# A change to a kernel

A Trainium2 kernel in raw Bass. Each change is traced through the code before it is run; then its result is given, and at the end why.

## The inputs

The reference program's inputs, by name, type and shape:

~~~text
L0_attn_x: float32 [8, 256, 128]
L0_attn_Wqkv: float32 [128, 384]
L0_attn_bqkv: float32 [384]
L0_attn_Wout: float32 [128, 128]
L0_attn_bout: float32 [128]
L0_attn_omega: float32 [2, 16, 8, 32]
L0_attn_quad_nodes: float32 [2]
L0_attn_quad_weights: float32 [2]
L0_ffn_wqkv: float32 [2, 128, 1536]
L0_ffn_q_scale: float32 [2, 64]
L0_ffn_k_scale: float32 [2, 64]
L0_ffn_wo: float32 [2, 512, 128]
L0_ffn_ln_g: float32 [2, 128]
L0_ffn_ln_b: float32 [2, 128]
L0_ffn_w1: float32 [2, 128, 682]
L0_ffn_b1: float32 [2, 682]
L0_ffn_w2: float32 [2, 341, 128]
L0_ffn_b2: float32 [2, 128]
~~~

## The kernel

This version passes the check below. Parts that the changes do not touch are left out, as marked.

~~~python
from contextlib import ExitStack
import concourse.bass as bass
import numpy as np
from concourse import mybir
P = 128
F32 = mybir.dt.float32
BF16 = mybir.dt.bfloat16
ALU = mybir.AluOpType
ACT = mybir.ActivationFunctionType
AXX = mybir.AxisListType.X
BATCH, SEQ, CH = 8, 256, 128
TILES = BATCH * SEQ // P
UPS = SEQ // P
DEPTH = 2
A_HEADS, A_DIM, A_M, A_R = 16, 8, 32, 2
A_FEAT = A_R * A_M
PAIRS = A_HEADS // 2
GROUPS = 2
GH = A_HEADS // GROUPS
GROWS = GH * A_DIM + GH
CLIP = 20.0
HEADS, DIM, WIN = 8, 64, 64
INNER = HEADS * DIM
HP = HEADS // 2
QK_SCALE = -8.0
KEYS = 2 * WIN
VCOL = DIM + 1
MASKED = 1e30
HID = CH * 4 * 2 // 3
HCH = -(-HID // P)
HLAST = HID - (HCH - 1) * P
EPS = 1e-5
def shape_constants():
    half = np.arange(0, DIM, 2, dtype=np.float32)
    inv_freq = (np.float32(1.0) / np.float32(10000.0) ** (half / np.float32(DIM))).astype(np.float32)
    t = np.arange(SEQ, dtype=np.float32)
    freqs = t[:, None] * inv_freq[None, :]
    base = ((half + np.float32(0.4 * DIM)) / np.float32(1.4 * DIM)).astype(np.float32)
    power = (t - SEQ // 2) / np.float32(WIN // 2)
    scale = base[None, :] ** power[:, None]
    cos, sin = np.cos(freqs), np.sin(freqs)
    cos, sin = np.concatenate([cos, cos], 1), np.concatenate([-sin, sin], 1)
# ... lines 43 to 45 left out
    rot = rot.reshape(2, UPS, P, 2, DIM).transpose(0, 2, 1, 3, 4).astype(np.float32)
    q = np.arange(WIN)[:, None] + WIN
    k = np.arange(KEYS)[None, :]
    seen = (k <= q) & (q <= k + WIN)
    mask = np.where(seen, 0.0, MASKED)
    first = np.where(seen & (k >= WIN), 0.0, MASKED)
    masks = np.stack([np.concatenate([first, mask]), np.concatenate([mask, mask])], 1)
    s = np.arange(P)
    causal = (s[:, None] <= s[None, :]).astype(np.float32)
    owner = (s[:, None] // A_DIM == np.arange(A_HEADS)[None, :]).astype(np.float32)
    node = ((s[:, None] // A_M) % A_R == np.arange(A_R)[None, :]).astype(np.float32)
# ... lines 57 to 61 left out
def build(nc, x, Wqkv, bqkv, Wout, bout, omega, nodes, weights, wqkv, q_scale, k_scale, wo, ln_g, ln_b,
          w1, b1, w2, b2, c_rot_cos, c_rot_sin, c_masks, c_ident, c_causal, c_owner, c_node, out):
    with ExitStack() as ctx:
        def sb(name, shape, dt=F32):
            return ctx.enter_context(nc.sbuf_tensor(name, shape, dt))
        def sem(name):
            return ctx.enter_context(nc.semaphore(name))
        x1 = sb("x1", [P, TILES, CH])
        xc = sb("xc", [P, TILES, CH])
        ident = sb("ident", [P, P])
# ... lines 72 to 83 left out
        omega_rows = sb("omega_rows", [P, A_R, A_M])
        omega_pad = sb("omega_pad", [P, A_HEADS, A_FEAT])
        quad = sb("quad", [P, 2, A_R])
        quad_t = sb("quad_t", [P, 8, A_R])
# ... lines 88 to 93 left out
        x_rstd = sb("x_rstd", [P, TILES])
        st6 = sb("st6", [P, 2, UPS, 6])
        st2 = sb("st2", [P, 2, UPS, 2])
        rstd = sb("rstd", [P, 2, UPS])
        a_ss = sb("a_ss", [P, UPS * 2 * A_HEADS])
        a_rn = sb("a_rn", [P, UPS * 2 * A_HEADS])
        xn = sb("xn", [P, UPS, CH])
        xnT = sb("xnT", [P, SEQ])
        a_qkv = sb("a_qkv", [P, UPS, 3 * CH])
        a_sq = sb("a_sq", [P, UPS, 2 * CH])
        a_qkn = sb("a_qkn", [P, UPS, 2 * CH])
        a_qkT = sb("a_qkT", [P, 2, SEQ])
        a_exp = sb("a_exp", [P, 2, 2, SEQ])
        a_qf = sb("a_qf", [P, 2, SEQ])
        a_kz = sb("a_kz", [P, 2, 2, SEQ])
        a_S = sb("a_S", [P, 2, SEQ + P])
        a_vz = sb("a_vz", [P, UPS, GROUPS, GH * (GROWS + A_DIM)])
        a_oT = sb("a_oT", [GROWS, GROUPS, SEQ])
        a_den = sb("a_den", [P, 2, UPS * GROUPS * GH])
        a_o = sb("a_o", [P, UPS, CH])
        a_oT2 = sb("a_oT2", [P, SEQ])
        a_y = sb("a_y", [P, UPS, CH])
        b_wqkv = sb("b_wqkv", [P, 3 * INNER])
        b_wo = sb("b_wo", [P, HP, CH])
        qk_scale = sb("qk_scale", [P, 2, DIM])
        t_cos = sb("t_cos", [P, UPS, 2, DIM])
        t_sin = sb("t_sin", [P, UPS, 2, DIM])
        hT = sb("hT", [P, WIN + SEQ + 1])
        b_x = sb("b_x", [P, CH])
        b_sq = sb("b_sq", [P, 2 * INNER])
        b_ss = sb("b_ss", [P, 2 * HEADS])
        b_rn = sb("b_rn", [P, 2 * HEADS])
        b_qk_rot = sb("b_qk_rot", [P, 2 * INNER])
        b_ra = sb("b_ra", [P, 2 * INNER])
# ... lines 128 to 155 left out
        wide = [ctx.enter_context(nc.psum_tensor(f"wide{i}", [P, 1024], F32)) for i in range(3)]
        bank = [ctx.enter_context(nc.psum_tensor(f"bank{i}", [P, 512], F32)) for i in range(2)]
# ... lines 158 to 162 left out
        zeroed = sem("zeroed")
# ... lines 164 to 179 left out
        den_ready = sem("den_ready")
# ... lines 181 to 187 left out
        vz_ready = sem("vz_ready")
        aqkn_ready = sem("aqkn_ready")
        aqkT_ps = sem("aqkT_ps")
        aqkT_sb = sem("aqkT_sb")
# ... lines 192 to 194 left out
        aS_ps = sem("aS_ps")
        aS_diag = sem("aS_diag")
        aS_off = sem("aS_off")
        av_done = sem("av_done")
        aoT_sb = sem("aoT_sb")
        ao_ps = sem("ao_ps")
        ao_ready = sem("ao_ready")
# ... lines 202 to 252 left out
        CONST_LOADS = 15
        ATTN_LOADS = 4
        FFN_LOADS = 13
        TABLE_OPS = 3 * UPS
        STEPS_B = TILES
        STEPS_C = BATCH
        block = ctx.enter_context(nc.Block())
        def xt(buf, b, u=0, n=1):
            return buf[:, bass.ds(b * UPS + u, n), :]
        def flat(t):
            return t.rearrange("p a c -> p (a c)")
        def one(buf, b, u):
            return flat(xt(buf, b, u))
        @block.sync
        def _(sp):
            xv = x.rearrange("b (u p) c -> p (b u) c", p=P)
            for part in range(4):
                lo = part * TILES // 4
                sp.dma_start(x1[:, lo:lo + TILES // 4, :], xv[:, lo:lo + TILES // 4, :]).then_inc(x_loaded, 16)
            for dst, src in ((ident, c_ident), (causal, c_causal), (owner, c_owner), (node_sel, c_node),
                             (rot_cos, c_rot_cos), (rot_sin, c_rot_sin), (masks_f, c_masks),
                             (a_wqkv, Wqkv), (a_wout, Wout)):
                sp.dma_start(dst[:], src).then_inc(const_loaded, 16)
            sp.dma_start(a_bqkv[:], bqkv.partition_broadcast(P)).then_inc(const_loaded, 16)
            sp.dma_start(a_bout[:], bout.partition_broadcast(P)).then_inc(const_loaded, 16)
            for r in range(A_R):
                sp.dma_start(omega_rows[:, r, :], omega[r].rearrange("h d m -> (h d) m")).then_inc(const_loaded, 16)
            sp.dma_start(quad[:, 0, :], nodes.partition_broadcast(P)).then_inc(const_loaded, 16)
            sp.dma_start(quad[:, 1, :], weights.partition_broadcast(P)).then_inc(const_loaded, 16)
            for l in range(DEPTH):
                if l:
                    sp.wait_ge(wo_ps, l * STEPS_B)
                    sp.wait_ge(tables_ready, l * TABLE_OPS)
                sp.dma_start(b_wqkv[:], wqkv[l]).then_inc(attn_w_loaded, 16)
                sp.dma_start(b_wo[:], wo[l].rearrange("(k p) n -> p k n", p=P)).then_inc(attn_w_loaded, 16)
                sp.dma_start(qk_scale[:, 0, :], q_scale[l].partition_broadcast(P)).then_inc(attn_w_loaded, 16)
                sp.dma_start(qk_scale[:, 1, :], k_scale[l].partition_broadcast(P)).then_inc(attn_w_loaded, 16)
                if l:
                    sp.wait_ge(xc_ready, (l + 1) * STEPS_C)
                    sp.wait_ge(fhnT_sb, l * STEPS_C)
                    sp.wait_ge(gelu_sb, l * STEPS_C)
                    sp.wait_ge(xb_ready, l * STEPS_C)
                else:
                    sp.wait_ge(zeroed, 7)
                for g in range(2):
                    sp.dma_start(c_w1[:, g, 0:HID], w1[l][:, g * HID:(g + 1) * HID]).then_inc(ffn_w_loaded, 16)
                    for c in range(HCH):
                        n = P if c < HCH - 1 else HLAST
                        at = g * HID + c * P
                        sp.dma_start(c_b1[0:n, g, c:c + 1], b1[l][at:at + n].unsqueeze(1)).then_inc(ffn_w_loaded, 16)
                sp.dma_start(c_w2[:, 0:HCH - 1, :],
                             w2[l][0:(HCH - 1) * P].rearrange("(k p) n -> p k n", p=P)).then_inc(ffn_w_loaded, 16)
                sp.dma_start(c_w2[0:HLAST, HCH - 1, :], w2[l][(HCH - 1) * P:HID]).then_inc(ffn_w_loaded, 16)
                sp.dma_start(c_b2[:], b2[l].partition_broadcast(P)).then_inc(ffn_w_loaded, 16)
                sp.dma_start(c_lg[:], ln_g[l].unsqueeze(1)).then_inc(ffn_w_loaded, 16)
                sp.dma_start(c_lb[:], ln_b[l].unsqueeze(1)).then_inc(ffn_w_loaded, 16)
            ov = out.rearrange("b (u p) c -> p (b u) c", p=P)
            for part in range(4):
                lo = part * TILES // 4
                sp.wait_ge(f_ready, part + 1)
                sp.dma_start(ov[:, lo:lo + TILES // 4, :], f_y[:, lo:lo + TILES // 4, :]).then_inc(out_stored, 16)
            sp.wait_ge(out_stored, 4 * 16)
        ZEROED = 7
        SET = UPS * GROUPS + 5
        @block.gpsimd
        def _(pool):
            G = nc.gpsimd
            for buf in (c_w1, c_w2, c_b1, a_kz, a_vz, hT, b_kz):
                G.memset(buf[:], 0.0).then_inc(zeroed, 1)
            pool.wait_ge(zeroed, ZEROED)
            for u in range(UPS):
                for g in range(GROUPS):
                    first = GH * A_DIM
                    G.memset(a_vz[:, u, g, first:first + (GH - 1) * (GROWS + 1) + 1:GROWS + 1],
                             1.0).then_inc(zeroed, 1)
            G.memset(b_v[:], 1.0).then_inc(zeroed, 1)
            G.memset(power[:, 0:1], -0.5).then_inc(zeroed, 1)
            G.memset(power[:, 1:2], 0.5).then_inc(zeroed, 1)
            G.memset(power[:, 2:3], EPS).then_inc(zeroed, 1)
            G.memset(power[:, 3:4], 0.0).then_inc(zeroed, 1)
            pool.wait_ge(zeroed, ZEROED + SET)
            def inverse_root(out, x):
                shape = list(out.shape)
                G.tensor_tensor(x, x, power[:, 2:3].broadcast_to(shape), ALU.add)
                pool.drain()
                return G.tensor_tensor(out, x, power[:, 0:1].broadcast_to(shape), ALU.pow)
            def copied(out, x, b):
                if isinstance(b, int):
                    return G.tensor_tensor(out, x, power[:, 3:4].unsqueeze(2).broadcast_to(list(out.shape)), ALU.add)
                return G.tensor_copy(out, x)
            def inverse_norm(out, x):
                G.tensor_tensor(out, x, power[:, 0:1].broadcast_to(list(out.shape)), ALU.pow)
                pool.drain()
                return G.tensor_scalar(out, out, 1e12, None, ALU.min)
            pool.wait_ge(root_in, 1)
            G.tensor_tensor(quad_t[:, 4], quad_t[:, 3], power[:, 1:2].broadcast_to([P, A_R]),
                            ALU.pow).then_inc(root_ready, 1)
            def a_rstds(i, g):
                pool.wait_ge(a_var[i], g + 1)
                inverse_root(rstd[:, i], st2[:, i, :, 1]).then_inc(a_rstd[i], 1)
            def a_head_norms(g):
                pool.wait_ge(a_ss_ready, g + 1)
                inverse_norm(a_rn[:], a_ss[:]).then_inc(a_rn_ready, 1)
            def a_step(g, front, back, back2):
                if back2:
                    a_rstds(1, g - 2)
                if front:
                    a_head_norms(g + 1)
                if back:
                    a_rstds(0, g - 1)
            for i, tiles in enumerate((slice(0, UPS), slice(UPS, TILES))):
# ... lines 364 to 374 left out
            with pool.Fori(0, DEPTH) as l:
# ... lines 376 to 378 left out
                for u in range(UPS):
                    G.tensor_tensor(t_cos[:, u], rot_cos[:, u], qk_scale[:], ALU.mult).then_inc(tables_ready, 1)
                    for half in range(2):
                        here = slice(half * DIM // 2, (half + 1) * DIM // 2)
                        there = slice((1 - half) * DIM // 2, (2 - half) * DIM // 2)
                        G.tensor_tensor(t_sin[:, u, :, here], rot_sin[:, u, :, here],
                                        qk_scale[:, :, there], ALU.mult).then_inc(tables_ready, 1)
                def taken(m, b, u):
                    pool.wait_ge(hT_ps, m)
                    copied(b_x[:].unsqueeze(1), xt(xc, b, u), b).then_inc(bx_ready, 1)
                def head_norms(m):
                    pool.wait_ge(b_ss_ready, m + 1)
                    inverse_norm(b_rn[:], b_ss[:]).then_inc(b_rn_ready, 1)
# ... lines 392 to 401 left out
                def stream_out(b):
                    copied(c_x[:], xt(xc, b, 0, UPS), b).then_inc(cx_ready, 1)
                    pool.drain()
                    G.tensor_tensor(xt(xc, b, 0, UPS), c_x[:], c_b2[:].unsqueeze(1).broadcast_to([P, UPS, CH]),
                                    ALU.add).then_inc(xb_ready, 1)
                def rstds(m):
                    pool.wait_ge(c_var, m + 1)
                    inverse_root(c_rstd[:], c_st2[:, :, 1]).then_inc(c_rstd_ready, 1)
                def c_read(m):
                    pool.wait_ge(fT_ps, m)
                    pool.wait_ge(xb_ready, m)
# ... lines 413 to 432 left out
        def _(act):
            def copy(dst, src):
                return nc.scalar.activation(dst, src, ACT.Copy)
            def same(dst, src):
                return nc.scalar.activation(dst, src, ACT.Identity)
# ... lines 438 to 441 left out
            def a_front1(g):
                act.wait_ge(xnT_ps, g + 1)
                copy(xnT[:], bank[0][:, 0:SEQ]).then_inc(xnT_sb, 1)
            def a_front2(g):
                act.wait_ge(aqkv_sb, (g + 1) * UPS)
                nc.scalar.activation(a_sq[:], a_qkv[:, :, 0:2 * CH], ACT.Square).then_inc(asq_sb, 1)
            def a_front3(g):
                act.wait_ge(aqkT_ps, g + 1)
                copy(a_qkT[:], bank[0][:].rearrange("p (a t) -> p a t", a=2)).then_inc(aqkT_sb, 1)
            def a_pair_exp(g, p):
                act.wait_ge(feat_ps, g * PAIRS + p + 1)
                at = p % 2 * 512
                nc.scalar.activation(a_exp[:, p % 2], wide[0][:, at:at + 512].rearrange("p (a t) -> p a t", a=2),
                                     ACT.Exp, bias=feat_bias[:, 0:1]).then_inc(feat_exp, 1)
            def a_pair_off(g, p):
                act.wait_ge(aS_ps, g * PAIRS + p + 1)
                copy(a_S[:, :, SEQ:SEQ + P],
                     wide[1][:, 512:512 + SEQ].rearrange("p (h t) -> p h t", t=P)).then_inc(aS_off, 1)
            def a_values(g):
                for u in range(UPS):
                    copy(a_vz[:, u].rearrange("p g (h c) -> p g h c", c=GROWS + A_DIM)[:, :, :, 0:A_DIM],
                         a_qkv[:, u, 2 * CH:3 * CH].rearrange("p (g h d) -> p g h d", g=GROUPS, d=A_DIM)
                         ).then_inc(vz_ready, 1)
            def a_step(g, front, pairs, back):
                for k in range(PAIRS):
                    if pairs:
                        a_pair_exp(g, k)
                    if k == 3 and front:
                        a_front2(g + 1)
                    if k == 0 and back or k > 0 and pairs:
                        a_pair_off(g, k - 1)
                    if k == 0 and front:
                        a_front1(g + 1)
                    if k == 1 and back:
                        act.wait_ge(av_done, g)
                        if pairs:
                            a_values(g)
                        copy(a_oT[:],
                             wide[2][0:GROWS].rearrange("p (g c) -> p g c", c=512)[:, :, 0:SEQ]).then_inc(aoT_sb, 1)
                    if k == 5 and back:
                        act.wait_ge(ao2_ps, g)
                        copy(a_oT2[:], bank[1][:, 0:SEQ]).then_inc(ao2_sb, 1)
                if front:
                    a_front3(g + 1)
            a_front1(0)
            a_front2(0)
            a_front3(0)
            act.wait_ge(zeroed, ZEROED + SET)
            act.wait_ge(prep_done, 1)
            a_values(0)
            a_step(0, True, True, False)
            with act.Fori(1, BATCH - 1) as g:
                a_step(g, True, True, True)
            a_step(BATCH - 1, False, True, True)
            a_step(BATCH, False, False, True)
            with act.Fori(0, DEPTH) as l:
                def b_shifted(m, u):
                    act.wait_ge(hT_ps, m + 1)
                    at = WIN + u * P
                    copy(hT[0:64, at:at + P], bank[0][0:64, 0:P]).then_inc(hT_sb, 1)
                    copy(hT[64:P, at + 1:at + 1 + P], bank[0][64:P, 0:P]).then_inc(hT_sb, 1)
                def b_squares(m):
                    for a in range(2):
                        here = slice(a * INNER, (a + 1) * INNER)
                        act.wait_ge(qk_ps, m * 2 + 1 + a)
                        nc.scalar.activation(b_sq[:, here], wide[1][:, here], ACT.Square).then_inc(sq_sb, 1)
                def b_values(m, u):
                    act.wait_ge(v_ps, m + 1)
                    copy(b_v[:, u, :, :, 0:DIM],
                         wide[2][:].rearrange("p (w h d) -> p w h d", w=2, h=HEADS)).then_inc(v_sb, 1)
                def b_queries_keys(m, u):
                    act.wait_ge(qkT_ps, m + 1)
                    each = wide[2][:].rearrange("p (a k t) -> p a k t", a=2, t=P)
                    copy(b_qT[:], each[:, 0]).then_inc(qT_sb, 1)
                    at = WIN + u * P
                    for hh in range(2):
                        rows = slice(64 * hh, 64 * hh + 64)
                        copy(b_kz[rows, :, hh, at:at + P], each[rows, 1]).then_inc(kz_sb, 1)
                def b_exp(m, half):
                    if half == 0:
                        act.wait_ge(mx_ready, m + 1)
                    for h in range(half * HEADS // 2, (half + 1) * HEADS // 2):
                        last = nc.scalar.activation(b_p[:, h], wide[0][:, h * KEYS:(h + 1) * KEYS], ACT.Exp,
                                                    bias=b_mx[:, h:h + 1], scale=-1.0)
                    last.then_inc(p_exp, 1)
                def b_step(m, u, ahead1, ahead2):
# ... lines 528 to 540 left out
                    act.wait_ge(oT_ps, m + 1)
                    copy(b_oT[:], bank[0][:].rearrange("p (k t) -> p k t", t=P)).then_inc(oT_sb, 1)
                m0 = l * STEPS_B
                b_shifted(m0, 0)
# ... lines 545 to 554 left out
                def c_shifted(m):
                    act.wait_ge(fT_ps, m + 1)
                    same(hT[0:64, WIN:WIN + SEQ], wide[2][0:64, 512:512 + SEQ]).then_inc(fT_sb, 1)
                    same(hT[64:P, WIN + 1:WIN + 1 + SEQ], wide[2][64:P, 512:512 + SEQ]).then_inc(fT_sb, 1)
                def c_gelus(m, first):
                    act.wait_ge(w1_gate_ps, m + 1)
                    if not first:
                        act.wait_ge(act_ready, m * HCH)
                    for c in range(HCH):
                        last = nc.scalar.activation(c_gelu[:, c], wide[1][:, c * SEQ:(c + 1) * SEQ], ACT.Gelu,
                                                    bias=c_b1[:, 1, c:c + 1])
                    last.then_inc(gelu_sb, 1)
                def c_affine(m):
                    act.wait_ge(fhnT_ps, m + 1)
                    nc.scalar.activation(c_hT[:], bank[0][:, 0:SEQ], ACT.Identity, bias=c_lb[:],
                                         scale=c_lg[:]).then_inc(fhnT_sb, 1)
                def c_step(m, ahead, first=False):
                    if ahead >= 3:
                        c_shifted(m + 3)
                    if ahead >= 1:
                        c_gelus(m + 1, first)
                    if ahead >= 2:
                        c_affine(m + 2)
# ... lines 578 to 588 left out
        def _(dve):
            V = nc.vector
            def mult(out, a, b):
                return V.tensor_tensor(out, a, b, ALU.mult)
            def stats(tiles, st6, st2, own=True):
                if own:
                    dve.drain()
                for i, t in enumerate(tiles):
                    V.bn_stats(st6[:, i], t)
                dve.drain()
                for i in range(len(tiles)):
                    last = V.bn_aggr(st2[:, i], st6[:, i])
                return last
            def normalised(out, t, i, st2, rstd):
                return V.tensor_scalar(out, t, st2[:, i, 0:1], rstd[:, i:i + 1], ALU.subtract, ALU.mult)
            def then(ins):
                ins.then_inc(prep_dve, 1)
                prep_count[0] += 1
                dve.wait_ge(prep_dve, prep_count[0])
            prep_count = [0]
            dve.wait_ge(const_loaded, CONST_LOADS * 16)
            V.tensor_scalar(quad_t[:, 0], quad[:, 1], 1.0 / A_M, 2.0 ** -63, ALU.mult, ALU.max).then_inc(quad_logs_in, 1)
            V.tensor_copy(masks[:], masks_f[:].unsqueeze(2).broadcast_to([P, 2, 4, KEYS])).then_inc(masks_ready, 1)
            V.tensor_copy(ident_bf[:], ident[:]).then_inc(masks_ready, 1)
            then(V.tensor_scalar(quad_t[:, 2], quad[:, 1], 0.0, None, ALU.is_gt))
            V.tensor_scalar(quad_t[:, 3], quad[:, 0], 0.0, 2.0, ALU.max, ALU.mult).then_inc(root_in, 1)
            dve.wait_ge(root_ready, 1)
            then(mult(omega_rows[:], omega_rows[:], quad_t[:, 4].unsqueeze(2).broadcast_to([P, A_R, A_M])))
# ... lines 617 to 625 left out
            then(V.tensor_scalar(quad_t[:, 7, 0:1], feat_bias[:, 1:2], -CLIP, None, ALU.add))
            V.tensor_scalar(quad_t[:, 7, 1:2], feat_bias[:, 1:2], CLIP, None, ALU.add).then_inc(feat_bias_ready, 1)
            then(mult(feat_sel[:, 0], quad_t[:, 2], node_sel[:]))
            then(V.tensor_reduce(out=feat_sel[:, 1, 0:1], in_=feat_sel[:, 0], axis=AXX, op=ALU.add))
            dve.wait_ge(feat_ends_exp, 1)
            then(mult(feat_ends[:], feat_ends[:], feat_sel[:, 1, 0:1].broadcast_to([P, 2])))
            V.tensor_copy(quad_t[:, 5], quad_t[:, 4]).then_inc(prep_done, 1)
            def a_front1(g):
                for u in range(UPS):
                    at = bass.ds(g * UPS + u, 1)
                    V.tensor_scalar(xn[:, u], one(x1, g, u), x_st2[:, at, 0], x_rstd[:, at],
                                    ALU.subtract, ALU.mult).then_inc(xn_ready, 1)
            def a_front2(g):
                dve.wait_ge(aqkv_ps, g + 1)
                for u in range(UPS):
                    V.tensor_tensor(a_qkv[:, u], bank[u][:, 0:3 * CH], a_bqkv[:], ALU.add).then_inc(aqkv_sb, 1)
            def a_front3(g):
                dve.wait_ge(asq_sb, g + 1)
                V.tensor_reduce(out=a_ss[:], in_=a_sq[:].rearrange("p u (h d) -> p (u h) d", d=A_DIM),
                                axis=AXX, op=ALU.add).then_inc(a_ss_ready, 1)
            def a_front3b(g):
                dve.wait_ge(a_rn_ready, g + 1)
                dve.wait_ge(aqkv_sb, (g + 1) * UPS)
                for u in range(UPS):
                    r = a_rn[:, u * 2 * A_HEADS:(u + 1) * 2 * A_HEADS].unsqueeze(2)
                    mult(a_qkn[:, u].rearrange("p (h d) -> p h d", d=A_DIM),
                         a_qkv[:, u, 0:2 * CH].rearrange("p (h d) -> p h d", d=A_DIM),
                         r.broadcast_to([P, 2 * A_HEADS, A_DIM])).then_inc(aqkn_ready, 1)
            def a_pair_clip(g, p):
                dve.wait_ge(feat_exp, g * PAIRS + p + 1)
                V.tensor_scalar(a_qf[:, p % 2], a_exp[:, p % 2, 0], feat_ends[:, 0:1], feat_ends[:, 1:2],
                                ALU.max, ALU.min).then_inc(feat_clip, 1)
                for hh in range(2):
                    rows = slice(64 * hh, 64 * hh + 64)
                    V.tensor_scalar(a_kz[rows, p % 2, hh], a_exp[rows, p % 2, 1], feat_ends[rows, 0:1],
                                    feat_ends[rows, 1:2], ALU.max, ALU.min).then_inc(feat_clip, 1)
            def a_pair_diag(g, p):
                dve.wait_ge(aS_ps, g * PAIRS + p + 1)
                mult(a_S[:, :, 0:SEQ].rearrange("p h (a t) -> p h a t", t=P),
                     wide[1][:, 0:512].rearrange("p (h a t) -> p h a t", h=2, t=P),
                     causal[:].unsqueeze(1).unsqueeze(1).broadcast_to([P, 2, 2, P])).then_inc(aS_diag, 1)
            def a_outputs(g):
                dve.wait_ge(ao_ps, g + 1)
                o_v = bank[1][:, 0:UPS * GROUPS * GROWS].rearrange("p (a c) -> p a c", c=GROWS)
                V.tensor_scalar(a_den[:, 0].rearrange("p (a h) -> p a h", h=GH), o_v[:, :, GH * A_DIM:GROWS],
                                1e-6, None, ALU.max).then_inc(den_ready, 1)
                dve.wait_ge(den_ready, g * 2 + 1)
                V.reciprocal(a_den[:, 1], a_den[:, 0]).then_inc(den_ready, 1)
                dve.wait_ge(den_ready, g * 2 + 2)
                mult(a_o[:].rearrange("p u (g h d) -> p (u g) h d", g=GROUPS, d=A_DIM),
                     o_v[:, :, 0:GH * A_DIM].rearrange("p a (h d) -> p a h d", d=A_DIM),
                     a_den[:, 1].rearrange("p (a h) -> p a h", h=GH).unsqueeze(3)
                     .broadcast_to([P, UPS * GROUPS, GH, A_DIM])).then_inc(ao_ready, 1)
            def a_projected(g):
                dve.wait_ge(ay_ps, g + 1)
                V.tensor_tensor(a_y[:], bank[1][:, 0:SEQ].rearrange("p (u c) -> p u c", u=UPS),
                                a_bout[:].unsqueeze(1).broadcast_to([P, UPS, CH]), ALU.add)
                stats([a_y[:, u] for u in range(UPS)], st6[:, 0], st2[:, 0]).then_inc(a_var[0], 1)
            def a_residual(g):
                dve.wait_ge(a_rstd[0], g + 1)
                for u in range(UPS):
                    normalised(a_y[:, u], a_y[:, u], u, st2[:, 0], rstd[:, 0])
                dve.drain()
                V.tensor_tensor(xt(x1, g, 0, UPS), xt(x1, g, 0, UPS), a_y[:], ALU.add)
                stats([one(x1, g, u) for u in range(UPS)], st6[:, 1], st2[:, 1]).then_inc(a_var[1], 1)
            def a_input2(g):
                dve.wait_ge(a_rstd[1], g + 1)
                for u in range(UPS):
                    ins = normalised(one(xc, g, u), one(x1, g, u), u, st2[:, 1], rstd[:, 1])
                ins.then_inc(xc_ready, 1)
            def a_step(g, front, pairs, back, back2):
                for k in range(PAIRS):
                    if pairs:
                        a_pair_clip(g, k)
                    if k == PAIRS - 1 and front:
                        a_front3b(g + 1)
                    if k == 0 and back or k > 0 and pairs:
                        a_pair_diag(g, k - 1)
                    if k == 0 and front:
                        a_front1(g + 1)
                    if k == 0 and back2:
                        a_residual(g - 2)
                    if k == 2 and front:
                        a_front2(g + 1)
                    if k == 2 and back2:
                        a_input2(g - 2)
                    if k == 3 and front:
                        a_front3(g + 1)
                    if k == 3 and back:
                        a_outputs(g - 1)
                    if k == 6 and back:
                        a_projected(g - 1)
# ... lines 718 to 734 left out
            with dve.Fori(0, DEPTH) as l:
                each = "p (a h d) -> p a h d"
                halves = "p (a h b d) -> p a h b d"
                def b_cosine(m, u):
                    for a in range(2):
                        dve.wait_ge(sq_sb, m * 2 + 1 + a)
                        here = slice(a * INNER, (a + 1) * INNER)
                        mult(b_ra[:, here].rearrange("p (h d) -> p h d", d=DIM),
                             wide[1][:, here].rearrange("p (h d) -> p h d", d=DIM),
                             t_cos[:, u, a].unsqueeze(1).broadcast_to([P, HEADS, DIM])).then_inc(rot_a, 1)
                def b_sine(m, u):
                    src = wide[1][:].rearrange(halves, a=2, h=HEADS, b=2)
                    dst = b_rb[:].rearrange(halves, a=2, h=HEADS, b=2)
                    for half in range(2):
                        sin = t_sin[:, u, :, half * DIM // 2:(half + 1) * DIM // 2]
                        mult(dst[:, :, :, half, :], src[:, :, :, 1 - half, :],
                             sin.unsqueeze(2).broadcast_to([P, 2, HEADS, DIM // 2])).then_inc(rot_a, 1)
                def b_squared_norms(m):
                    V.tensor_reduce(out=b_ss[:], in_=b_sq[:].rearrange("p (h d) -> p h d", d=DIM),
                                    axis=AXX, op=ALU.add).then_inc(b_ss_ready, 1)
                def b_rotated(m):
                    dve.wait_ge(rot_a, m * 4 + 4)
                    V.tensor_tensor(b_ra[:], b_ra[:], b_rb[:], ALU.add).then_inc(rot_sum, 1)
                def b_normalised(m):
                    dve.wait_ge(rot_sum, m + 1)
                    dve.wait_ge(b_rn_ready, m + 1)
                    mult(b_qk_rot[:].rearrange("p (h d) -> p h d", d=DIM), b_ra[:].rearrange("p (h d) -> p h d", d=DIM),
                         b_rn[:].unsqueeze(2).broadcast_to([P, 2 * HEADS, DIM])).then_inc(rot_ready, 1)
                def b_maximum(m):
                    dve.wait_ge(s_ps, m + 1)
                    V.tensor_reduce(out=b_mx[:], in_=wide[0][:].rearrange("p (h j) -> p h j", j=KEYS),
                                    axis=AXX, op=ALU.min).then_inc(mx_ready, 1)
                def b_weighted(m):
                    dve.wait_ge(o_ps, m + 1)
                    o_v = wide[2][:].rearrange("p (g c) -> p g c", c=512)[:, :, 0:4 * VCOL]
                    o_v = o_v.rearrange("p g (h d) -> p g h d", d=VCOL)
                    rs = b_rs[:].rearrange("p (g h) -> p g h", g=2).unsqueeze(3)
                    V.reciprocal(rs, o_v[:, :, :, DIM:VCOL]).then_inc(rs_ready, 1)
                    dve.wait_ge(rs_ready, m + 1)
                    mult(b_o[:].rearrange("p (g h) d -> p g h d", g=2), o_v[:, :, :, 0:DIM],
                         rs.broadcast_to([P, 2, HEADS // 2, DIM])).then_inc(o_ready, 1)
                def b_step(m, b, u, ahead1, ahead2):
                    dve.wait_ge(pT_ps, m + 1)
# ... lines 778 to 812 left out
                def c_stats(m):
                    dve.wait_ge(fh_ps, m + 1)
                    stats(tiles, c_st6, c_st2, own=False).then_inc(c_var, 1)
                def c_normalised(m):
                    dve.wait_ge(c_rstd_ready, m + 1)
                    for u in range(UPS):
                        normalised(c_hn[:, u], tiles[u], u, c_st2, c_rstd).then_inc(fhn_ready, 1)
                def c_gated(m):
                    dve.wait_ge(w1_ps, m + 1)
                    dve.wait_ge(gelu_sb, m + 1)
                    for c in range(HCH):
                        V.scalar_tensor_tensor(out=c_act[:, c], in0=wide[0][:, c * SEQ:(c + 1) * SEQ],
                                               scalar=c_b1[:, 0, c:c + 1], in1=c_gelu[:, c],
                                               op0=ALU.add, op1=ALU.mult).then_inc(act_ready, 1)
                def c_added(m, b):
                    dve.wait_ge(xb_ready, m + 1)
                    V.tensor_tensor(xt(xc, b, 0, UPS), xt(xc, b, 0, UPS),
                                    wide[2][:, 0:SEQ].rearrange("p (u c) -> p u c", u=UPS),
                                    ALU.add).then_inc(xc_ready, 1)
                def c_step(m, b, ahead, first=False):
                    if ahead >= 2:
                        c_normalised(m + 2)
                    if ahead >= 3:
                        c_stats(m + 3)
                    if not first:
                        dve.wait_ge(w2_ps, m + 1)
                    if ahead >= 1:
                        c_gated(m + 1)
                    if not first:
                        c_added(m, b)
# ... lines 843 to 855 left out
                def tile(buf, i):
                    return flat(buf[:, bass.ds(f * part + i, 1), :])
# ... lines 858 to 865 left out
        def _(pe):
            T = nc.tensor
            def a_front1(g):
                pe.wait_ge(xn_ready, (g + 1) * UPS)
                for u in range(UPS):
                    last = T.transpose(bank[0][:, u * P:(u + 1) * P], xn[:, u], ident[:])
                last.then_inc(xnT_ps, 1)
            def a_front2(g):
                pe.wait_ge(xnT_sb, g + 1)
                for u in range(UPS):
                    last = T.matmul(bank[u][:, 0:3 * CH], xnT[:, u * P:(u + 1) * P], a_wqkv[:], start=True, stop=True)
                last.then_inc(aqkv_ps, 1)
            def a_front3(g):
                pe.wait_ge(aqkn_ready, (g + 1) * UPS)
                for a in range(2):
                    for u in range(UPS):
                        last = T.transpose(bank[0][:, a * SEQ + u * P:a * SEQ + (u + 1) * P],
                                           a_qkn[:, u, a * CH:(a + 1) * CH], ident[:])
                last.then_inc(aqkT_ps, 1)
            def a_pair_feat(g, p):
                half = p % 2 * 512
                T.matmul(wide[0][:, half:half + 512], omega_pad[:, 2 * p:2 * p + 2, :].rearrange("p a f -> p (a f)"),
                         a_qkT[:].rearrange("p a t -> p (a t)"), start=True, stop=True).then_inc(feat_ps, 1)
            def a_pair_scores(g, p):
                pe.wait_ge(feat_clip, g * (3 * PAIRS) + 3 * p + 3)
                for hh in range(2):
                    for keys, queries, at in ((1, 1, hh * SEQ), (0, 0, hh * SEQ + P), (0, 1, 512 + hh * P)):
                        last = T.matmul(wide[1][:, at:at + P], a_kz[:, p % 2, hh, keys * P:(keys + 1) * P],
                                        a_qf[:, p % 2, queries * P:(queries + 1) * P], start=True, stop=True)
                last.then_inc(aS_ps, 1)
            def a_pair_values(g, p):
                pe.wait_ge(aS_diag, g * PAIRS + p + 1)
                pe.wait_ge(aS_off, g * PAIRS + p + 1)
                for hh in range(2):
                    grp, h = divmod(2 * p + hh, GH)
                    cols = slice(h * GROWS, (h + 1) * GROWS)
                    at = grp * 512
                    T.matmul(wide[2][0:GROWS, at:at + SEQ], a_vz[:, 0, grp, cols], a_S[:, hh, P:P + SEQ],
                             start=h == 0, stop=False)
                    last = T.matmul(wide[2][0:GROWS, at + P:at + SEQ], a_vz[:, 1, grp, cols], a_S[:, hh, 0:P],
                                    start=False, stop=h == GH - 1)
                if p == PAIRS - 1:
                    last.then_inc(av_done, 1)
            def a_turned_back(g):
                for u in range(UPS):
                    for grp in range(GROUPS):
                        at = (u * GROUPS + grp) * GROWS
                        last = T.transpose(bank[1][:, at:at + GROWS], a_oT[:, grp, u * P:(u + 1) * P],
                                           ident[0:GROWS, 0:GROWS])
                last.then_inc(ao_ps, 1)
            def a_step(g, front, pairs, back):
                for k in range(PAIRS):
                    if k == 0:
                        if back:
                            a_pair_values(g - 1, PAIRS - 2)
                        if pairs:
                            pe.wait_ge(aqkT_sb, g + 1)
                    if pairs:
                        a_pair_feat(g, k)
                    if k == 3 and back:
                        if front:
                            pe.wait_ge(aqkv_sb, (g + 2) * UPS)
                        a_turned_back(g - 1)
                    if k == 1 and back:
                        a_pair_values(g - 1, PAIRS - 1)
                    if k >= 2 and pairs:
                        if k == 2:
                            pe.wait_ge(vz_ready, (g + 1) * UPS)
                            if back:
                                pe.wait_ge(aoT_sb, g)
                        a_pair_values(g, k - 2)
                    if k == 0 and back:
                        a_pair_scores(g - 1, PAIRS - 1)
                    if k >= 1 and pairs:
                        a_pair_scores(g, k - 1)
                    if k == 0 and front:
                        a_front1(g + 1)
                    if k == 1 and front:
                        a_front2(g + 1)
                    if k == 2 and back and not pairs:
                        pe.wait_ge(aoT_sb, g)
                    if k == 4 and back:
                        pe.wait_ge(ao_ready, g)
                        for u in range(UPS):
                            last = T.transpose(bank[1][:, u * P:(u + 1) * P], a_o[:, u], ident[:])
                        last.then_inc(ao2_ps, 1)
                    if k == 5 and back:
                        pe.wait_ge(ao2_sb, g)
                        for u in range(UPS):
                            last = T.matmul(bank[1][:, u * CH:(u + 1) * CH], a_oT2[:, u * P:(u + 1) * P], a_wout[:],
                                            start=True, stop=True)
                        last.then_inc(ay_ps, 1)
                    if k == PAIRS - 1 and front:
                        a_front3(g + 1)
            pe.wait_ge(const_loaded, CONST_LOADS * 16)
            a_front1(0)
# ... lines 962 to 970 left out
            with pe.Fori(0, DEPTH) as l:
                def b_stream(m):
                    pe.wait_ge(bx_ready, m + 1)
                    T.transpose(bank[0][:, 0:P], b_x[:], ident[:]).then_inc(hT_ps, 1)
                def b_qk(m, u):
                    pe.wait_ge(hT_sb, m * 2 + 2)
                    at = WIN + u * P
                    for a in range(2):
                        T.matmul(wide[1][:, a * INNER:(a + 1) * INNER], hT[:, at:at + P],
                                 b_wqkv[:, a * INNER:(a + 1) * INNER], start=True, stop=True).then_inc(qk_ps, 1)
                def b_values(u):
                    for w in range(2):
                        at = u * P + w * WIN
                        last = T.matmul(wide[2][:, w * INNER:(w + 1) * INNER], hT[:, at:at + KEYS],
                                        b_wqkv[:, 2 * INNER:3 * INNER], start=True, stop=True)
                    last.then_inc(v_ps, 1)
                def b_turn(m):
                    pe.wait_ge(v_sb, m + 1)
                    pe.wait_ge(rot_ready, m + 1)
                    for c in range(2 * HP):
                        last = T.transpose(wide[2][:, c * P:(c + 1) * P], b_qk_rot[:, c * P:(c + 1) * P], ident[:])
                    last.then_inc(qkT_ps, 1)
                def b_scores(u):
                    kind = 0 if u == 0 else 1
                    for half in range(2):
                        T.matmul(wide[0][:, half * 512:half * 512 + 512], ident_bf[:],
                                 masks[:, kind].rearrange("p h j -> p (h j)"), start=True, stop=False)
                        for k in range(half * HP // 2, (half + 1) * HP // 2):
                            for w in range(2):
                                at = u * P + w * WIN
                                last = T.matmul(wide[0][w * WIN:(w + 1) * WIN, k * 2 * KEYS:(k + 1) * 2 * KEYS],
                                                b_qT[:, k, w * WIN:(w + 1) * WIN], b_kz[:, k, :, at:at + KEYS],
                                                start=False, stop=k % 2 == 1)
                    last.then_inc(s_ps, 1)
                def b_queries_keys_out(m):
                    pe.wait_ge(qT_sb, m + 1)
                    pe.wait_ge(kz_sb, m * 2 + 2)
# ... lines 1008 to 1061 left out
                def c_stream(m):
                    pe.wait_ge(cx_ready, m + 1)
                    for u in range(UPS):
                        last = T.transpose(wide[2][:, 512 + u * P:512 + (u + 1) * P], c_x[:, u], ident[:])
                    last.then_inc(fT_ps, 1)
                def c_back(m):
                    pe.wait_ge(fT_sb, m * 2 + 2)
                    for u in range(UPS):
                        at = WIN + u * P
                        last = T.transpose(bank[1][:, u * P:(u + 1) * P], hT[:, at:at + P], ident[:])
                    last.then_inc(fh_ps, 1)
                def c_normed(m):
                    pe.wait_ge(fhn_ready, (m + 1) * UPS)
                    for u in range(UPS):
                        last = T.transpose(bank[0][:, u * P:(u + 1) * P], c_hn[:, u], ident[:])
                    last.then_inc(fhnT_ps, 1)
                def c_hidden(m, g):
                    for c in range(HCH):
                        last = T.matmul(wide[g][:, c * SEQ:(c + 1) * SEQ], c_w1[:, g, c * P:(c + 1) * P],
                                        c_hT[:], start=True, stop=True)
                    last.then_inc(w1_gate_ps if g else w1_ps, 1)
                def c_step(m, ahead, first=False):
                    if ahead >= 1:
                        pe.wait_ge(fhnT_sb, m + 2)
# ... lines 1086 to 1121 left out
_INS = ['L0_attn_x', 'L0_attn_Wqkv', 'L0_attn_bqkv', 'L0_attn_Wout', 'L0_attn_bout', 'L0_attn_omega',
        'L0_attn_quad_nodes', 'L0_attn_quad_weights', 'L0_ffn_wqkv', 'L0_ffn_q_scale', 'L0_ffn_k_scale',
        'L0_ffn_wo', 'L0_ffn_ln_g', 'L0_ffn_ln_b', 'L0_ffn_w1', 'L0_ffn_b1', 'L0_ffn_w2', 'L0_ffn_b2']
def kernel(**inputs):
# ... lines 1126 to 1130 left out
    for name, a in [(n, inputs[n]) for n in _INS] + list(constants.items()):
        a = np.ascontiguousarray(a)
        arrays[name] = a
        args.append(nc.dram_tensor(name, a.shape, mybir.dt.from_np(a.dtype), kind="ExternalInput").ap())
    result = nc.dram_tensor("result", (BATCH, SEQ, CH), F32, kind="ExternalOutput").ap()
# ... lines 1136 to 1139 left out
~~~

## The check

Each version is built for the chip and then run in the instruction-level simulator with its race detector on. The run must end, and the outputs must be finite and agree with the reference within bounds. A version can fail by a data race, a semaphore race, a deadlock, NaN or inf, wrong values, a read of memory that it has not written, or a refusal by the build. The simulator fills memory that was never written with NaN and refuses most reads of bytes that still belong to an earlier tile.

## Change 1, to the kernel above

~~~diff
--- before.py
+++ after.py
@@ -15,9 +15,9 @@
 A_HEADS, A_DIM, A_M, A_R = 16, 8, 32, 2
 A_FEAT = A_R * A_M
 PAIRS = A_HEADS // 2
-GROUPS = 2
-GH = A_HEADS // GROUPS
-GROWS = GH * A_DIM + GH
+QUAD = 32
+GH = P // QUAD
+GROUPS = A_HEADS // GH
 CLIP = 20.0
 HEADS, DIM, WIN = 8, 64, 64
 INNER = HEADS * DIM
@@ -106,10 +106,10 @@
         a_exp = sb("a_exp", [P, 2, 2, SEQ])
         a_qf = sb("a_qf", [P, 2, SEQ])
         a_kz = sb("a_kz", [P, 2, 2, SEQ])
-        a_S = sb("a_S", [P, 2, SEQ + P])
-        a_vz = sb("a_vz", [P, UPS, GROUPS, GH * (GROWS + A_DIM)])
-        a_oT = sb("a_oT", [GROWS, GROUPS, SEQ])
-        a_den = sb("a_den", [P, 2, UPS * GROUPS * GH])
+        a_S = sb("a_S", [P, 4, 2, SEQ + P])
+        a_vz = sb("a_vz", [P, UPS, A_HEADS, QUAD])
+        a_oT = sb("a_oT", [P, GROUPS, SEQ])
+        a_den = sb("a_den", [P, 2, UPS, A_HEADS])
         a_o = sb("a_o", [P, UPS, CH])
         a_oT2 = sb("a_oT2", [P, SEQ])
         a_y = sb("a_y", [P, UPS, CH])
@@ -313,18 +313,14 @@
                 sp.dma_start(ov[:, lo:lo + TILES // 4, :], f_y[:, lo:lo + TILES // 4, :]).then_inc(out_stored, 16)
             sp.wait_ge(out_stored, 4 * 16)
         ZEROED = 7
-        SET = UPS * GROUPS + 5
+        SET = 6
         @block.gpsimd
         def _(pool):
             G = nc.gpsimd
             for buf in (c_w1, c_w2, c_b1, a_kz, a_vz, hT, b_kz):
                 G.memset(buf[:], 0.0).then_inc(zeroed, 1)
             pool.wait_ge(zeroed, ZEROED)
-            for u in range(UPS):
-                for g in range(GROUPS):
-                    first = GH * A_DIM
-                    G.memset(a_vz[:, u, g, first:first + (GH - 1) * (GROWS + 1) + 1:GROWS + 1],
-                             1.0).then_inc(zeroed, 1)
+            G.memset(a_vz[:, :, :, A_DIM:A_DIM + 1], 1.0).then_inc(zeroed, 1)
             G.memset(b_v[:], 1.0).then_inc(zeroed, 1)
             G.memset(power[:, 0:1], -0.5).then_inc(zeroed, 1)
             G.memset(power[:, 1:2], 0.5).then_inc(zeroed, 1)
@@ -455,13 +451,12 @@
                                      ACT.Exp, bias=feat_bias[:, 0:1]).then_inc(feat_exp, 1)
             def a_pair_off(g, p):
                 act.wait_ge(aS_ps, g * PAIRS + p + 1)
-                copy(a_S[:, :, SEQ:SEQ + P],
+                copy(a_S[:, p % 4, :, SEQ:SEQ + P],
                      wide[1][:, 512:512 + SEQ].rearrange("p (h t) -> p h t", t=P)).then_inc(aS_off, 1)
             def a_values(g):
                 for u in range(UPS):
-                    copy(a_vz[:, u].rearrange("p g (h c) -> p g h c", c=GROWS + A_DIM)[:, :, :, 0:A_DIM],
-                         a_qkv[:, u, 2 * CH:3 * CH].rearrange("p (g h d) -> p g h d", g=GROUPS, d=A_DIM)
-                         ).then_inc(vz_ready, 1)
+                    copy(a_vz[:, u, :, 0:A_DIM],
+                         a_qkv[:, u, 2 * CH:3 * CH].rearrange("p (h d) -> p h d", d=A_DIM)).then_inc(vz_ready, 1)
             def a_step(g, front, pairs, back):
                 for k in range(PAIRS):
                     if pairs:
@@ -476,8 +471,7 @@
                         act.wait_ge(av_done, g)
                         if pairs:
                             a_values(g)
-                        copy(a_oT[:],
-                             wide[2][0:GROWS].rearrange("p (g c) -> p g c", c=512)[:, :, 0:SEQ]).then_inc(aoT_sb, 1)
+                        copy(a_oT[:], wide[2][:].rearrange("p (g t) -> p g t", t=SEQ)).then_inc(aoT_sb, 1)
                     if k == 5 and back:
                         act.wait_ge(ao2_ps, g)
                         copy(a_oT2[:], bank[1][:, 0:SEQ]).then_inc(ao2_sb, 1)
@@ -661,21 +655,22 @@
                                     feat_ends[rows, 1:2], ALU.max, ALU.min).then_inc(feat_clip, 1)
             def a_pair_diag(g, p):
                 dve.wait_ge(aS_ps, g * PAIRS + p + 1)
-                mult(a_S[:, :, 0:SEQ].rearrange("p h (a t) -> p h a t", t=P),
+                mult(a_S[:, p % 4, :, 0:SEQ].rearrange("p h (a t) -> p h a t", t=P),
                      wide[1][:, 0:512].rearrange("p (h a t) -> p h a t", h=2, t=P),
                      causal[:].unsqueeze(1).unsqueeze(1).broadcast_to([P, 2, 2, P])).then_inc(aS_diag, 1)
             def a_outputs(g):
                 dve.wait_ge(ao_ps, g + 1)
-                o_v = bank[1][:, 0:UPS * GROUPS * GROWS].rearrange("p (a c) -> p a c", c=GROWS)
-                V.tensor_scalar(a_den[:, 0].rearrange("p (a h) -> p a h", h=GH), o_v[:, :, GH * A_DIM:GROWS],
-                                1e-6, None, ALU.max).then_inc(den_ready, 1)
-                dve.wait_ge(den_ready, g * 2 + 1)
+                o_v = [bank[u][:].rearrange("p (h c) -> p h c", c=QUAD) for u in range(UPS)]
+                for u in range(UPS):
+                    V.tensor_scalar(a_den[:, 0, u].unsqueeze(2), o_v[u][:, :, A_DIM:A_DIM + 1],
+                                    1e-6, None, ALU.max).then_inc(den_ready, 1)
+                dve.wait_ge(den_ready, g * 3 + 2)
                 V.reciprocal(a_den[:, 1], a_den[:, 0]).then_inc(den_ready, 1)
-                dve.wait_ge(den_ready, g * 2 + 2)
-                mult(a_o[:].rearrange("p u (g h d) -> p (u g) h d", g=GROUPS, d=A_DIM),
-                     o_v[:, :, 0:GH * A_DIM].rearrange("p a (h d) -> p a h d", d=A_DIM),
-                     a_den[:, 1].rearrange("p (a h) -> p a h", h=GH).unsqueeze(3)
-                     .broadcast_to([P, UPS * GROUPS, GH, A_DIM])).then_inc(ao_ready, 1)
+                dve.wait_ge(den_ready, g * 3 + 3)
+                for u in range(UPS):
+                    ins = mult(a_o[:, u].rearrange("p (h d) -> p h d", d=A_DIM), o_v[u][:, :, 0:A_DIM],
+                               a_den[:, 1, u].unsqueeze(2).broadcast_to([P, A_HEADS, A_DIM]))
+                ins.then_inc(ao_ready, 1)
             def a_projected(g):
                 dve.wait_ge(ay_ps, g + 1)
                 V.tensor_tensor(a_y[:], bank[1][:, 0:SEQ].rearrange("p (u c) -> p u c", u=UPS),
@@ -893,33 +888,28 @@
                         last = T.matmul(wide[1][:, at:at + P], a_kz[:, p % 2, hh, keys * P:(keys + 1) * P],
                                         a_qf[:, p % 2, queries * P:(queries + 1) * P], start=True, stop=True)
                 last.then_inc(aS_ps, 1)
-            def a_pair_values(g, p):
-                pe.wait_ge(aS_diag, g * PAIRS + p + 1)
-                pe.wait_ge(aS_off, g * PAIRS + p + 1)
-                for hh in range(2):
-                    grp, h = divmod(2 * p + hh, GH)
-                    cols = slice(h * GROWS, (h + 1) * GROWS)
-                    at = grp * 512
-                    T.matmul(wide[2][0:GROWS, at:at + SEQ], a_vz[:, 0, grp, cols], a_S[:, hh, P:P + SEQ],
-                             start=h == 0, stop=False)
-                    last = T.matmul(wide[2][0:GROWS, at + P:at + SEQ], a_vz[:, 1, grp, cols], a_S[:, hh, 0:P],
-                                    start=False, stop=h == GH - 1)
-                if p == PAIRS - 1:
+            def a_values(g, grp):
+                pe.wait_ge(aS_diag, g * PAIRS + 2 * grp + 2)
+                pe.wait_ge(aS_off, g * PAIRS + 2 * grp + 2)
+                for keys in range(UPS):
+                    for j in range(GH):
+                        p, hh = 2 * grp + j // 2, j % 2
+                        weights = a_S[:, p % 4, hh, P:P + SEQ] if keys == 0 else a_S[:, p % 4, hh, 0:P]
+                        last = T.matmul(wide[2][j * QUAD:(j + 1) * QUAD, grp * SEQ + keys * P:(grp + 1) * SEQ],
+                                        a_vz[:, keys, grp * GH + j], weights,
+                                        start=keys == 0, stop=keys == UPS - 1)
+                if grp == GROUPS - 1:
                     last.then_inc(av_done, 1)
             def a_turned_back(g):
                 for u in range(UPS):
                     for grp in range(GROUPS):
-                        at = (u * GROUPS + grp) * GROWS
-                        last = T.transpose(bank[1][:, at:at + GROWS], a_oT[:, grp, u * P:(u + 1) * P],
-                                           ident[0:GROWS, 0:GROWS])
+                        last = T.transpose(bank[u][:, grp * P:(grp + 1) * P], a_oT[:, grp, u * P:(u + 1) * P],
+                                           ident[:])
                 last.then_inc(ao_ps, 1)
             def a_step(g, front, pairs, back):
                 for k in range(PAIRS):
-                    if k == 0:
-                        if back:
-                            a_pair_values(g - 1, PAIRS - 2)
-                        if pairs:
-                            pe.wait_ge(aqkT_sb, g + 1)
+                    if k == 0 and pairs:
+                        pe.wait_ge(aqkT_sb, g + 1)
                     if pairs:
                         a_pair_feat(g, k)
                     if k == 3 and back:
@@ -927,13 +917,13 @@
                             pe.wait_ge(aqkv_sb, (g + 2) * UPS)
                         a_turned_back(g - 1)
                     if k == 1 and back:
-                        a_pair_values(g - 1, PAIRS - 1)
-                    if k >= 2 and pairs:
-                        if k == 2:
+                        a_values(g - 1, GROUPS - 1)
+                    if k >= 3 and k % 2 and pairs:
+                        if k == 3:
                             pe.wait_ge(vz_ready, (g + 1) * UPS)
                             if back:
                                 pe.wait_ge(aoT_sb, g)
-                        a_pair_values(g, k - 2)
+                        a_values(g, k // 2 - 1)
                     if k == 0 and back:
                         a_pair_scores(g - 1, PAIRS - 1)
                     if k >= 1 and pairs:
~~~

### Trace

1. Hunks, in order.
   - Constants: `QUAD = 32`, `GH = 4`, `GROUPS = 4`; `GROWS` is gone.
   - Buffers: `a_S` gains four slots, `a_vz` becomes [P, 2, 16, 32], `a_oT` has 128 rows and 4 groups, `a_den` is [P, 2, 2, 16].
   - Pool: `SET = 6`, one memset of ones at column 8 of `a_vz`.
   - ACT: `a_pair_off` writes slot `p % 4`, `a_values` has a new view, and the `a_oT` copy reads all of `wide[2]`.
   - DVE: `a_pair_diag` writes slot `p % 4`; `a_outputs` reads both `bank[0]` and `bank[1]`, with `den_ready` at three per batch.
   - PE: `a_pair_values` becomes `a_values(g, grp)` over quadrants; `a_turned_back` writes `bank[0]` and `bank[1]`.
   - PE `a_step`: values of pairs at k=0, 1, 2.. are replaced by groups at k=3, 5, 7 and at k=1 of the next step; the `aoT_sb` wait moves from k=2 to k=3.

2. Sizes per partition. `a_S`: 3072 to 12288 B. `a_vz`: 2·2·640·4 = 10240 to 4096 B. `a_oT` stays at 2048 and `a_den` at 256. The net growth is 3072 B. Many allocations are left out, so the total cannot be formed.

3. Pool counts. After the seven memsets come `a_vz`, `b_v` and four of `power`: six, equal to `SET`. The wait on `ZEROED` orders the zero memset of `a_vz` before the ones. ACT waits `ZEROED + SET` before `a_values(0)`. Counts agree.

4. Is the accumulation in `wide[2]` sound? Group 0 writes columns 0:256 and group 1 columns 256:512 of the first bank; groups 2 and 3 use the second. For keys=0 each j writes partitions 32j..32j+31 with `start=True`, then keys=1 adds into columns 128:256. The Trainium skill's PSUM page says a start clears bits over one bank and only the quadrants written. So j=1 leaves j=0's bits alone, and group 1's start comes after group 0 has finished, its data kept. Output partitions 0, 32, 64, 96 are the legal column tile starts. Column tiles may share a bank. The arithmetic holds.

5. Layout on the way back. Output row 32j+c becomes column `grp*128 + 32j + c` of `bank[u]`, which is head `4*grp + j`, column c. `o_v[u]` with c=32 gives 16 heads, values at 0:8, denominator at 8. One bank holds exactly 512 columns. `a_den` waits: batch g raises 3g+1, 3g+2, 3g+3, matching `g * 3 + 2` and `g * 3 + 3`. Each DVE operation has at most one PSUM input.

6. Is `bank[0]` free at `a_turned_back(g - 1)`? With front, `aqkv_sb >= (g + 2) * UPS` says DVE has read both banks. Without front, the last user was the qk transpose, read by ACT before `aqkT_sb >= g + 1`, waited at k=0. The next PE writer of either bank after the DVE read sits behind `ao_ready` at k=4. Its increment is on the last mult, and DVE is strict FIFO. `bank[0]` closes.

7. `a_oT` before its read: at k=3 with pairs, `a_turned_back(g-1)` is issued above `pe.wait_ge(aoT_sb, g)`. With front, the wait on `aqkv_sb` helps: DVE's `a_front2(g+1)` at k=2 follows `a_pair_clip(g, 2)`, which waits `feat_exp` 8g+3, and ACT's exp of pair 2 follows the `a_oT` copy at k=1. That orders the copy. In step g=7, front is False, and nothing replaces it: PE's latest waits there are `feat_clip` 24g+6 at k=2, satisfied by the exp of pair 1, which ACT runs before the copy. So the read of `a_oT` in step 7 is unordered against ACT's write. This is one real gap.

8. The removed waits. `a_pair_values(g, p)` waited `aS_diag` and `aS_off` at g·8+p+1, and stood directly before `a_pair_scores(g, p + 1)` at every k. Those waits also protected `wide[1]`, which every pair's scores overwrite at the same columns 0:512 and 512:768. Does anything still protect it?
   First trip, g=0. k=1: feat(1), scores(0) writes `wide[1]` and gives `aS_ps` = 1. k=2: feat(2), no values since k<3, then scores(1), whose only wait is `feat_clip >= 6`.
   DVE at k=1: `a_pair_clip(0, 1)` raises `feat_clip` to 6, and only afterwards `a_pair_diag(0, 0)` reads `wide[1][:, 0:512]`. ACT at k=1: exp(1), then `a_pair_off(0, 0)` reads `wide[1][:, 512:768]`.
   `feat_clip` 6 therefore proves exp(1) and clip(1), not diag(0) or off(0). The waits of `a_front2(1)` at k=1 concern `xnT_sb`, raised by ACT at k=0. They do not reach these reads either.

9. Middle trips. At k=3 `a_values(g, 0)` waits `aS_diag` and `aS_off` at 8g+2, so scores(2) is safe. At k=4 scores(3) has no wait on pair 2's readers; k=6 likewise for pair 4. At k=0 of the next step, scores(g-1, 7) has `aqkT_sb`, which covers ACT's off(6), but DVE's diag(6) comes after `a_front3b` and clip(7), so it stays uncovered. At k=1 `a_values(g-1, 3)` waits all eight pairs, so scores(g, 0) is safe. All odd pairs are exposed. `a_S` having four slots protects only the SBUF side.

10. Slot reuse in `a_S`: diag(4) writes slot 0 after `aS_ps` 8g+5, raised by scores(4) at k=5, behind group 0's values at k=3 on PE, whose matmuls complete in program order. Closes.

11. Hang test: group 3 at k=1 needs pair 7's diag and off, issued at k=0 on DVE and ACT after scores(g-1, 7) at k=0 on PE. ACT's `av_done` wait at k=1 follows. No cycle appears. `vz_ready` is raised at ACT k=1 and waited at PE k=3.

12. Weighing. Step 8's fault arises in the very first batch, with no ordering path between PE's write of `wide[1]` for pair 1 and the reads by DVE and ACT of pair 0. It is both a same-bytes conflict and a bank conflict. Step 7's fault is later. Wrong values would be a consequence, but a race detector meets the unordered pair first. Build refusal is less likely, as the operands are legal and growth is small. The forecast is a data race on `wide[1]` at `a_pair_scores(0, 1)`.

Verdict before the run: it fails with a data race (chance of passing: 4 in 100).

### Result

The version failed with a data race.

~~~text
PsumBankConflict: PSUM bank conflict (core 0): DVE READ(wide1) and the earlier PE WRITE(wide1) both use PSUM bank 2, partitions 0-31, and nothing orders them: the earlier instruction is PE instruction #26 and engine DVE is only synchronized with PE instructions through #18.
Prior Instruction I-1728 :  PE Matmult out=[dt.float32@wide1_set+384:[[1024, 128], [1, 128]]] in=[dt.float32@a_qf_set+256:[[512, 128], [1, 128]], dt.float32@a_kz_set+768:[[1024, 128], [1, 128]]] start_tensor_calc=True stop_tensor_calc=True tile_size=(128, 128) tile_position=(0, 0) 
Current Instruction I-895 : DVE TensorTensor wait:S[aS_ps]>=1 out=[dt.float32@a_S_set:[[3072, 128], [384, 2], [1, 256]]] in=[dt.float32@wide1_set:[[1024, 128], [1, 512]], dt.float32@causal_set:[[128, 128], [0, 2], [0, 2], [1, 128]]] op=AluOpType.mult  update:S[aS_diag]++1
~~~

## Trying a fix

Step 8 found it: `wide1+384` with `a_qf+256` and `a_kz+768` is pair 1 of `a_pair_scores`, and the DVE read at `aS_ps>=1` is pair 0's diagonal. Each score write needs both previous readers finished. Step 7's separate gap needs `aoT_sb` before `a_turned_back`.

~~~diff
--- before.py
+++ after.py
@@ -883,4 +883,7 @@
                          a_qkT[:].rearrange("p a t -> p (a t)"), start=True, stop=True).then_inc(feat_ps, 1)
             def a_pair_scores(g, p):
+                if p:
+                    pe.wait_ge(aS_diag, g * PAIRS + p)
+                    pe.wait_ge(aS_off, g * PAIRS + p)
                 pe.wait_ge(feat_clip, g * (3 * PAIRS) + 3 * p + 3)
                 for hh in range(2):
@@ -916,4 +919,5 @@
                         if front:
                             pe.wait_ge(aqkv_sb, (g + 2) * UPS)
+                        pe.wait_ge(aoT_sb, g)
                         a_turned_back(g - 1)
                     if k == 1 and back:
~~~

Pairs 1 to 7 now wait for both readers of the previous pair; pair 0 follows the wait for all eight in group 3, or has no predecessor. The awaited reads depend only on earlier PE work, and the next increments need the guarded scores, so no cycle or semaphore race appears. The `aoT_sb` wait follows `av_done` from k=1. What remains is a hidden fault in the quadrant accumulation or in left-out lines; that is the smaller risk. Chance of passing: 86 in 100.

The patched version passed the check.

The pass confirms both hunks together, in the simulator only; it was not run on a chip. It cures the `wide[1]` race and keeps the grouped values. What goes is scores running ahead of the previous pair's readers. The `aoT_sb` hunk was not tested alone. With it, the `aoT_sb` wait that follows at k = 3, before the group values, is redundant. In the last step the wait at k = 2 comes before the new one, and either of the two would do.

## Why change 1 failed

The deciding rule is in the code and the message: a reused PSUM buffer needs every reader finished before its next write. `aS_diag` and `aS_off`, awaited for the values of the previous pair, protected it; four slots of `a_S` protect only SBUF. By the Trainium skill's PSUM page, a PE write and a DVE read of one bank and quadrant at once raise `PSUM_COLLISION` and spoil reads. A chip would be exposed; not run.

The trace in hindsight. The forecast was right, and step 8 decided it. Its "directly before" is too wide for k = 0, where the `aqkT_sb` wait and `a_pair_feat` could stand between; the old waits still came ahead of the scores.

Step 2 is false. "`a_oT` stays at 2048": 4·256·4 = 4096 B, up from 2048. "The net growth is 3072 B": 9216 − 6144 + 2048 = 5120 B.

Step 9 is partly false. "k=6 likewise for pair 4": with `back`, PE passes `pe.wait_ge(ao2_sb, g)` at k = 5, and ACT makes that copy after `a_pair_off(g, 4)`. Only DVE's read of pair 4 is then exposed. Its claim that `aqkT_sb` covers ACT's off(6) holds for the middle trips that it names, but does not carry over to the last step: `a_step(BATCH, ...)` has no `pairs`, so PE skips that wait, and both readers of pair 6 are exposed to `a_pair_scores(g - 1, 7)`.

Step 6 is too wide in one sentence: "Without front, the last user was the qk transpose" holds for step 7 only. In step 8 the last user of `bank[0]` was `a_turned_back(6)`, whose DVE reads PE awaited through `ao_ready` at k = 4 of step 7. Its conclusion stands.

Step 7's gap, `a_oT` read in batch step 7 before its copy is proven, holds on recount. The patched version closes it with `pe.wait_ge(aoT_sb, g)` before `a_turned_back(g - 1)`. No message tests it.

To carry over. When a change batches or postpones consumers and gives only the SBUF copy more slots, list the waits that left with the old consumer. Check that each producer's write is still ordered after every earlier reader of the PSUM buffer it reuses, by its own wait or through others, and see whether the remaining semaphore is raised before or after that read.
